# A change to a kernel

A Trainium2 kernel in raw Bass. Each change is traced through the code before it is run; then its result is given, and at the end why.

## The inputs

From the reference program:

~~~python
kernel_name = 'mk_lm_tower_d1_tok_ids512_r4_3669be'
~~~

The reference program's inputs, by name, type and shape:

~~~text
x: int32 [8, 512]
L0_tok_emb_weight: float32 [125, 128]
L0_tok_conv_weight: float32 [128, 1, 2]
L0_attn_init_states: float32 [4, 64]
L0_attn_A: float32 [64, 64]
L0_attn_B: float32 [128, 256]
L0_attn_C: float32 [256, 128]
L0_attn_D: float32 [128, 128]
L0_ffn_ln_g: float32 [128]
L0_ffn_ln_b: float32 [128]
L0_ffn_attn_w: float32 [128, 128]
L0_ffn_attn_b: float32 [128]
L0_ffn_gate_w: float32 [8, 128]
L0_ffn_fc1_w: float32 [8, 512, 128]
L0_ffn_fc1_b: float32 [8, 512]
L0_ffn_fc2_w: float32 [8, 128, 512]
L0_ffn_fc2_b: float32 [8, 128]
L0_ffn_next_w: float32 [128, 128]
L0_ffn_next_b: float32 [128]
~~~

## The kernel

This version passes the check below. Parts that the changes do not touch are left out, as marked.

~~~python
from contextlib import ExitStack
import concourse.bass as bass
import numpy as np
from concourse import mybir
ALU = mybir.AluOpType
ACT = mybir.ActivationFunctionType
AX = mybir.AxisListType
F32 = mybir.dt.float32
BF16 = mybir.dt.bfloat16
F32R = mybir.dt.float32r
I32 = mybir.dt.int32
P = 128
NB = 8
L = 512
T = 16
NCH = L // T
NG = 2
GB = NB // NG
VOC = 125
NH, DH = 4, 64
NP = NH * DH // P
CH = 128
NE, HID = 8, 512
HC = HID // P
TQ = P // NCH
NQ = T // TQ
EXT = T + 1
HALF = L // 2
QMAX = 127.0
EPS = 1e-5
ROUND = 12582912.0
E2 = float(np.exp(np.float32(2.0)))
NS = 2
LEVELS = NCH.bit_length() - 1
HID_SLOTS = 4
CORR_SLOTS = 4
DVE_ROUND = NB - 2
HT_SLOTS = 4
LAG = 4
PA_COLS = dict(a=P, at=P, b=NP * P, init=NP, ln_g=1, ln_b=1, attn_b=1, next_b=1,
               fc1_b=NE * HC, fc2_b=NE)
PC_COLS = dict(ident=P, iota=1)
PB_COLS = dict(nw=CH, c=NP * CH, d=CH, attn=CH)
def spans(cols):
    out, at = {}, 0
    for name, n in cols.items():
        out[name] = slice(at, at + n)
        at += n
    return out, at
PA, PA_N = spans(PA_COLS)
PB, PB_N = spans(PB_COLS)
PC, PC_N = spans(PC_COLS)
def build(nc, ids, rows, emb, conv, pack_a, pack_b, pack_c, sel, fc1, fc2, out):
    with ExitStack() as ctx:
        def sb(name, shape, dt=F32):
            return ctx.enter_context(nc.sbuf_tensor(name, shape, dt))
        def sem(name):
            return ctx.enter_context(nc.semaphore(name))
# ... lines 59 to 64 left out
        with ExitStack() as embedding:
            def sb_embedding(name, shape, dt=F32):
                return embedding.enter_context(nc.sbuf_tensor(name, shape, dt))
# ... lines 68 to 77 left out
        out_p = [out_hi, sb("out_lo", [P, NE, HC * CH], F32R)]
# ... lines 79 to 93 left out
        with ExitStack() as scan_only:
            def sb_scan(name, shape):
                return scan_only.enter_context(nc.sbuf_tensor(name, shape, F32))
# ... lines 97 to 100 left out
        gel = sb("gel", [P, 2, L])
        res = sb("res", [P, 2, L])
# ... lines 103 to 107 left out
        X = sb("X", [P, NG, NP * GB, T, NCH])
        corr = sb("corr", [P, CORR_SLOTS, NP * GB, NCH])
        E = sb("E", [P, NG, NP * GB, NCH])
# ... lines 111 to 115 left out
        mv2 = sb("mv2", [P, NB, NQ, 2])
        sq = sb("sq", [P, 2, 2, NQ])
        rstd2 = sb("rstd2", [P, NB, 2, NQ])
        with ExitStack() as early:
            def sb_early(name, shape, dt=F32):
                return early.enter_context(nc.sbuf_tensor(name, shape, dt))
# ... lines 122 to 131 left out
        xp = sb("xp", [P, NQ * CH])
        hT = sb("hT", [P, HT_SLOTS, L])
        xa = sb("xa", [P, NQ * CH])
        xaT_p = [sb(f"xaT_p{s}", [P, 2, 2, HALF], F32R) for s in range(NS)]
        bank = [ctx.enter_context(nc.psum_tensor(f"bank{n}", [P, 512], F32)) for n in range(8)]
# ... lines 137 to 162 left out
        rstd2_ready, xp_ready = sem("rstd2_ready"), sem("xp_ready")
# ... lines 164 to 167 left out
        fc1_done, hid_ready, o_done, gel_ready = sem("fc1_done"), sem("hid_ready"), sem("o_done"), sem("gel_ready")
# ... lines 169 to 171 left out
        res_ready = sem("res_ready")
        stored = [sem("stored0"), sem("stored1")]
        def powers(n0, n1):
            return pw[:, n0:n1 + 1, :].rearrange("p n m -> p (n m)")
# ... lines 176 to 191 left out
        N_POW = len(prep)
        N_PREP = N_POW + 1
        PARTS = ((0, 0), (1, 0), (0, 1))
        def step_of(n):
            return pw[:, T, :] if n == 0 else pk[:, n, :]
        def ks_src(g, lv):
            return E[:, g, :, 0:NCH - 2 ** lv]
        def ks_dst(g, lv):
            return E[:, g, :, 2 ** lv:NCH]
        def ks_bank(g, lv):
            n = NP * GB * (NCH - 2 ** lv)
            return bank[(2, 6)[g]][:, 0:n].rearrange("p (a k) -> p a k", a=NP * GB)
        def x_step(g, i):
            return X[:, g, :, i, :]
        def expert(b, half):
            return (2 * b + half) % NE
        G0_STEPS = (0, 0, 0, 0, 0, 1, 2, 3, 4, 6)
        U_DVE = (2, 2, 2, 2, 2, 4, 4, 4)
        PREP_ROUND = ((1, 0), (1, 0), (1, 0), (1, 1), (1, 1), (1, 1), (1, 1), (1, 1), (1, 1), (1, 1))
        FUSE_STEPS = (6, 7, 8, 9, 12, 13, 14, 15)
        FUSED_FRONT = len(FUSE_STEPS) * NP // HC
        WITH_SECOND = 8
        PLAN = (
            ("step",), ("step",), ("step",), ("doubling", "fuse"), ("doubling", "fuse"), (), (), (),
            ("doubling", "fuse"), ("doubling", "fuse"), ("doubling",), (),
            ("second",), ("second",), ("second",), ("second",),
            ("second", "second"), ("second", "second"), ("second", "second"), ("second", "second"),
            ("second",), ("second",), ("second",), ("second",))
        def embed_round_steps(b):
            return range(sum(G0_STEPS[:b]), sum(G0_STEPS[:b + 1]))
        def prep_tasks(b, after):
            first = sum(map(sum, PREP_ROUND[:b])) + (PREP_ROUND[b][0] if after else 0)
            return range(first, first + PREP_ROUND[b][after])
        def numbered(plan):
            done, out = dict(step=LEVELS + WITH_SECOND, doubling=0, fuse=FUSED_FRONT, second=0), []
            for names in plan:
                place = []
                for name in names:
                    place.append((name, done[name]))
                    done[name] += 1
                out.append(place)
            assert done == dict(step=T, doubling=LEVELS, fuse=NE, second=T)
            return out
        plan = numbered(PLAN)
        def scan_work(j, n):
            return plan[8 * (j + 3) + n]
        P2_BANKS = ((4, 5, 0, 1), (6, 7))
        def fuse_bank(e):
            return bank[(0 if e < FUSED_FRONT else 4) + e % 2]
        def second_bank(g, i):
            return bank[P2_BANKS[g][i % len(P2_BANKS[g])]][:, 0:NP * GB * NCH]
        def out_bank(b):
            return bank[0 if b >= NB - 3 and (NB - 1 - b) % 2 == 0 else 7]
        def wait_low(engine, part):
            k = part - 8 * DVE_ROUND
            if k < 0:
                engine.wait_ge(hid_lo_ready, part + 1)
            elif k % 2 == 0:
                engine.wait_ge(hid_lo_ready, 8 * DVE_ROUND + k // 2 + 1)
            else:
                engine.wait_ge(hid_lo_dve, k // 2 + 1)
        with nc.Block() as block:
            @block.sync
            def _(sp):
                sp.dma_start(emb_w[:], emb).then_inc(ld_emb, 16)
                sp.dma_start(ids_i[:], ids).then_inc(ld_ids, 16)
                sp.dma_start(rowsel[:].rearrange("r j p -> r (j p)"), rows).then_inc(ld_ids, 16)
                sp.dma_start(pa[:], pack_a).then_inc(ld_pa, 16)
                sp.dma_start(pw[:, 1, :], pack_a[:, PA["a"]]).then_inc(ld_pa, 16)
                sp.dma_start(pb[:], pack_b).then_inc(ld_pb, 16)
                sp.dma_start(fc2_w[:].rearrange("p (e m) -> p e m", e=NE), fc2).then_inc(ld_fc2, 16)
                sp.dma_start(sel_f[:], sel).then_inc(ld_sel, 16)
                sp.dma_start(fc1_w[:], fc1).then_inc(ld_fc1, 16)
                for b in range(NB):
                    sp.wait_ge(res_ready, b + 1)
                    sp.dma_start(out[b], res[:, b % 2, :]).then_inc(stored[b % 2], 16)
                for s in range(2):
                    sp.wait_ge(stored[s], 16 * (NB // 2))
            @block.gpsimd
            def _(pool):
                nc.gpsimd.memset(ones1[:], 1.0).then_inc(pool_const, 1)
                nc.gpsimd.memset(neg_half[:], -0.5).then_inc(pool_const, 1)
                link = [0]
                def chained(ins):
                    link[0] += 1
                    ins.then_inc(pool_link, 1)
                    pool.wait_ge(pool_link, link[0])
                pool.wait_ge(pool_const, 2)
                pool.wait_ge(ld_pa, 32)
                for g in range(NG):
                    for a in range(NP):
                        nc.gpsimd.tensor_copy(E[:, g, a * GB:(a + 1) * GB, 0],
                                              pa[:, PA["init"]][:, a:a + 1].broadcast_to([P, GB])).then_inc(init_ready, 1)
                for b in range(NB):
                    pool.wait_ge(mv1_ready, b + 1)
                    r = rstd1[:, b, :]
                    chained(nc.gpsimd.tensor_scalar(tmp1[:, 0, :], mv1[:, b, :, 1], EPS, None, ALU.add))
                    chained(nc.gpsimd.tensor_tensor(r, tmp1[:, 0, :], neg_half[:, 0:NQ], ALU.pow))
                    chained(nc.gpsimd.tensor_tensor(tmp1[:, 1, :], mv1[:, b, :, 0], r, ALU.mult))
                    nc.gpsimd.tensor_scalar(shift1[:, b, :], tmp1[:, 1, :], -1.0, None, ALU.mult).then_inc(rstd1_ready, 1)
                pool.wait_ge(ld_sel, 16)
                nc.gpsimd.tensor_copy(sel_r[:], sel_f[:]).then_inc(sel_ready, 1)
                for e in range(NE):
                    if e == 0:
                        pool.wait_ge(ld_fc1, 16)
                    s = slice(e * HID, (e + 1) * HID)
                    chained(nc.gpsimd.tensor_copy(fc1_p[0][:, s], fc1_w[:, s]))
                    nc.gpsimd.tensor_tensor(fc1_p[1][:, s], fc1_w[:, s], fc1_p[0][:, s].bitcast(F32),
                                            ALU.subtract).then_inc(fc1_split, 1)
                for j in range(-3, NB):
                    for n in range(8):
                        if 0 <= j < DVE_ROUND or (j >= DVE_ROUND and n % 2 == 0):
                            m, (half, c) = 8 * j + n, divmod(n, HC)
                            pool.wait_ge(hid_ready, m + 1)
                            if j >= 1:
                                pool.wait_ge(o_done, 2 * (j - 1) + half + 1)
                            nc.gpsimd.tensor_tensor(hid_p[1][:, half, c, :], hid_f[:, m % HID_SLOTS, :],
                                                    hid_p[0][:, half, c, :].bitcast(F32),
                                                    ALU.subtract).then_inc(hid_lo_ready, 1)
                        if j < 0:
                            for what, i in scan_work(j, n):
                                if what == "doubling":
                                    pool.wait_ge(ks_copied, i + 1)
                                    nc.gpsimd.tensor_tensor(ks_dst(1, i), ks_dst(1, i), corr[:, i % 2, :, 2 ** i:NCH],
                                                            ALU.add).then_inc(ks_ready[1], 1)
                                if what == "second":
                                    pool.wait_ge(corr_ready, i + 1)
                                    nc.gpsimd.tensor_tensor(x_step(1, i), x_step(1, i), corr[:, i % CORR_SLOTS],
                                                            ALU.add).then_inc(x2_ready[1], 1)
                        b = j + 2
                        if n == 3 and 0 <= b < NB:
                            pool.wait_ge(v2_ready, b + 1)
                            nc.gpsimd.tensor_tensor(rstd2[:, b, :, :].rearrange("p s q -> p (s q)"),
                                                    sq[:, b % 2, :, :].rearrange("p s q -> p (s q)"), neg_half[:],
                                                    ALU.pow).then_inc(rstd2_ready, 1)
            @block.scalar
            def _(act):
                act.dma_start(conv_w[:], conv[0:1, :].broadcast_to([P, 2 * CH])).then_inc(ld_conv, 16)
                act.dma_start(pc[:], pack_c).then_inc(ld_pc, 16)
                act.wait_ge(pool_const, 1)
                nc.scalar.activation(warm[:], ones1[0:1, 0:1], ACT.Gelu)
                def copy_out_prep(t):
                    act.wait_ge(prep_done, t + 1)
                    src = bank[4 + t % 2]
                    if t < N_POW:
                        dst = prep[t][0]
                        nc.scalar.activation(dst, src[:, 0:dst.shape[1]], ACT.Copy).then_inc(prep_ready, 1)
                    else:
                        nc.scalar.activation(attn_m[:], src[:, P:P + CH], ACT.Copy)
                        nc.scalar.activation(attn_c[:], src[:, 0:1], ACT.Identity, bias=pa[:, PA["attn_b"]])
                        nc.scalar.activation(out_c[:], src[:, 1:1 + NE], ACT.Identity,
                                             bias=pa[:, PA["next_b"]]).then_inc(prep_ready, 1)
                def copy_fused(e):
                    act.wait_ge(fused_done, e + 1)
                    nc.scalar.activation(out_p[0][:, e, :], fuse_bank(e)[:], ACT.Copy).then_inc(fused_ready, 1)
                def copy_step(g, i):
                    for a in range(NP):
                        act.wait_ge(step_done[g], NP * i + a + 1)
                        src = bank[6 + a][:, 0:GB * NCH].rearrange("p (b k) -> p b k", k=NCH)
                        s = slice(a * GB, (a + 1) * GB)
                        nc.scalar.activation(X[:, g, s, i, :], src, ACT.Copy).then_inc(x_ready[g], 1)
                        if i == T - 1:
                            nc.scalar.activation(E[:, g, s, 1:NCH], src[:, :, 0:NCH - 1],
                                                 ACT.Copy).then_inc(ends_ready[g], 1)
                act.wait_ge(ld_pa, 32)
                for b in range(NB + 2):
                    if b < NB:
                        act.wait_ge(gat_done, b + 1)
                        if b == 0:
                            act.wait_ge(tab_ready, 1)
                        nc.scalar.activation(h[:, b, :], bank[2][:], ACT.Relu, scale=scale_h[:]).then_inc(h_ready, 1)
                    for t in prep_tasks(b, 0):
                        copy_out_prep(t)
                    if b >= 2:
                        act.wait_ge(u_t_done, b - 1)
                        nc.scalar.activation(uT[:, b - 2, :, :].rearrange("p i k -> p (i k)"), bank[3][:],
                                             ACT.Copy).then_inc(uT_ready, 1)
                    for t in prep_tasks(b, 1):
                        copy_out_prep(t)
                    if 1 <= b <= NB and U_DVE[b - 1] < NQ:
                        act.wait_ge(rstd1_ready, b)
                        if b == 1:
                            act.wait_ge(h_ready, 1)
                        if b >= 3:
                            act.wait_ge(u_t_done, b - 2)
                        for q in range(U_DVE[b - 1], NQ):
                            s = slice(q * CH, (q + 1) * CH)
                            last = nc.scalar.activation(u[:, (b - 1) % 2, s], h[:, b - 1, s], ACT.Identity,
                                                        scale=rstd1[:, b - 1, q:q + 1], bias=shift1[:, b - 1, q:q + 1])
                        last.then_inc(u_act_ready, 1)
                    for i in embed_round_steps(b):
                        copy_step(0, i)
                for t in range(sum(map(sum, PREP_ROUND)), N_PREP):
                    copy_out_prep(t)
                for lv in range(LEVELS):
                    copy_step(1, lv)
                for i in range(LEVELS, LEVELS + WITH_SECOND):
                    copy_step(1, i)
                def gelu_out(j):
                    act.wait_ge(o_done, 2 * j + 2)
                    if j >= 2:
                        act.wait_ge(res_ready, j - 1)
                    for half in range(2):
                        e = expert(j, half)
                        s = slice(half * HALF, (half + 1) * HALF)
                        last = nc.scalar.activation(gel[:, j % 2, s], out_bank(j)[:, s], ACT.Gelu,
                                                    bias=out_c[:, e:e + 1])
                    last.then_inc(gel_ready, 1)
                for j in range(-3, NB):
                    for n in range(8):
                        if j < 0:
                            for what, i in scan_work(j, n):
                                if what == "step":
                                    copy_step(1, i)
                                if what == "second":
                                    act.wait_ge(p2_done[1], i + 1)
                                    if i == 0:
                                        act.wait_ge(ks_ready[1], LEVELS)
                                    if i >= CORR_SLOTS:
                                        act.wait_ge(x2_ready[1], i + 1 - CORR_SLOTS)
                                    nc.scalar.activation(corr[:, i % CORR_SLOTS], second_bank(1, i).rearrange(
                                        "p (a k) -> p a k", k=NCH), ACT.Copy).then_inc(corr_ready, 1)
                                if what == "fuse":
                                    copy_fused(i)
                                if what == "doubling":
                                    act.wait_ge(ks_done[1], i + 1)
                                    if i >= 2:
                                        act.wait_ge(ks_ready[1], i - 1)
                                    nc.scalar.activation(corr[:, i % 2, :, 2 ** i:NCH], ks_bank(1, i),
                                                         ACT.Copy).then_inc(ks_copied, 1)
                        if n == LAG - 1 and j >= 1:
                            gelu_out(j - 1)
                        if j >= 0:
                            m, (half, c) = 8 * j + n, divmod(n, HC)
                            act.wait_ge(fc1_done, m + 1)
                            if m >= HID_SLOTS:
                                wait_low(act, m - HID_SLOTS)
                            if j >= 1:
                                act.wait_ge(o_done, 2 * (j - 1) + half + 1)
                            e = expert(j, half)
                            bias = pa[:, PA["fc1_b"]][:, e * HC + c:e * HC + c + 1]
# ... lines 433 to 440 left out
                        if n == 2 and b < NB:
                            act.wait_ge(rt_done, b + 1)
                            if b >= 2:
                                act.wait_ge(R_done, 2 * (b - 1))
                            nc.scalar.activation(r_T[:, b % 2, :], bank_rt, ACT.Copy).then_inc(rT_ready, 1)
                        b = j + 1
                        if n == 2 and 0 <= b < NB:
                            act.wait_ge(xa_t_done, b + 1)
                            if b >= 2:
                                act.wait_ge(fc1_done, 8 * (b - 1))
                            nc.scalar.activation(
                                xaT_p[0][:, b % 2, :, :].rearrange("p s (i k) -> p s i k", i=T),
# ... lines 453 to 455 left out
                        if n == 4 and 0 <= b < NB:
                            act.wait_ge(h_t_done, b + 1)
                            if b >= HT_SLOTS:
                                act.wait_ge(res_ready, b + 1 - HT_SLOTS)
                            nc.scalar.activation(hT[:, b % HT_SLOTS, :], bank[4][:], ACT.Copy).then_inc(hT_ready, 1)
                gelu_out(NB - 1)
            @block.vector
            def _(dve):
                link = [0]
                def chained(ins):
                    link[0] += 1
                    ins.then_inc(dve_link, 1)
                    dve.wait_ge(dve_link, link[0])
# ... lines 469 to 472 left out
                chained(nc.vector.tensor_reduce(scale_c[:], conv_w[:], AX.X, ALU.max, apply_absolute_value=True))
                nc.vector.tensor_scalar(scale_c[:], scale_c[:], 1.0 / QMAX, None, ALU.mult).then_inc(scale_c_ready, 1)
                dve.wait_ge(amax_t_done, 1)
                nc.vector.tensor_reduce(amax_row[:], bank[6][0:1, 0:VOC], AX.X, ALU.max).then_inc(amax_row_ready, 1)
                dve.wait_ge(scale_c_ready, 1)
                chained(nc.vector.reciprocal(inv_c[:], scale_c[:]))
                chained(nc.vector.tensor_scalar(q_c[:], conv_w[:], inv_c[:], None, ALU.mult))
                nc.vector.tensor_scalar(q_c[:], q_c[:], ROUND, -ROUND, ALU.add, ALU.add).then_inc(q_c_ready, 1)
                dve.wait_ge(ld_ids, 32)
                nc.vector.tensor_scalar(ids_b[:], ids_i[:], -1.0, float(VOC - 1), ALU.max, ALU.min).then_inc(ids_ready, 1)
# ... lines 483 to 492 left out
                nc.vector.tensor_tensor(scale_h[:], scale_e[:], scale_c[:], ALU.mult)
                nc.vector.tensor_tensor(tab[:, 1], prod[:], tab[:, 0], ALU.subtract).then_inc(tab_ready, 1)
                def one_hot(b):
                    for s in range(2):
                        n = 2 * b + s
                        dve.wait_ge(idb_done, n + 1)
                        if b >= 2:
                            dve.wait_ge(gat_done, b - 1)
                        w = EXT * NCH // 2
                        nc.vector.tensor_scalar(onehot[:, b % 2, s * w:(s + 1) * w], bank[n % 2][0:VOC, 0:w],
                                                pc[0:VOC, PC["iota"]], None, ALU.is_equal).then_inc(oh_ready, 1)
                def statistics(b, st, st_ready, mv, mv_ready):
                    for q in range(NQ):
                        last = nc.vector.bn_stats(st[:, b % 2, q, :], h[:, b, q * CH:(q + 1) * CH])
                    last.then_inc(st_ready, 1)
                    dve.wait_ge(st_ready, b + 1)
                    for q in range(NQ):
                        last = nc.vector.bn_aggr(mv[:, b, q, :], st[:, b % 2, q, :])
                    last.then_inc(mv_ready, 1)
# ... lines 512 to 532 left out
                nc.vector.tensor_scalar(attn_g[:], pb[:, PB["attn"]], pa[:, PA["ln_g"]], None,
                                        ALU.mult).then_inc(attn_g_ready, 1)
                dve.wait_ge(ld_pc, 16)
                nc.vector.tensor_scalar(centre[:], ident, -1.0 / CH, None, ALU.add).then_inc(centre_ready, 1)
                def ks_add(lv):
                    dve.wait_ge(ks_done[0], lv + 1)
                    nc.vector.tensor_tensor(ks_dst(0, lv), ks_dst(0, lv), ks_bank(0, lv), ALU.add).then_inc(ks_ready[0], 1)
                def p2_add(i):
                    dve.wait_ge(p2_done[0], i + 1)
                    src = second_bank(0, i).rearrange("p (a k) -> p a k", k=NCH)
                    nc.vector.tensor_tensor(x_step(0, i), x_step(0, i), src, ALU.add).then_inc(x2_ready[0], 1)
                def fused_lo(e):
                    dve.wait_ge(fused_ready, e + 1)
                    nc.vector.tensor_tensor(out_p[1][:, e, :], fuse_bank(e)[:], out_p[0][:, e, :].bitcast(F32),
                                            ALU.subtract).then_inc(fused_lo_ready, 1)
                dve.wait_ge(gat_done, NB)
                dve.wait_ge(rstd1_ready, NB)
                dve.wait_ge(u_t_done, NB)
                for e in range(FUSED_FRONT):
                    dve.wait_ge(fused_done, e + 1)
                    nc.vector.tensor_copy(out_p[0][:, e, :], fuse_bank(e)[:]).then_inc(fused_ready, 1)
                    fused_lo(e)
                for lv in range(LEVELS):
# ... lines 556 to 558 left out
                def scan_part(j, places):
                    for n in places:
                        for what, i in scan_work(j, n):
                            if what == "fuse":
                                fused_lo(i)
                def high_parts(j, places):
                    if DVE_ROUND <= j < NB:
                        for n in places:
                            half, c = divmod(n, HC)
                            m = 8 * j + n
                            dve.wait_ge(full_ready, m + 1 - 8 * DVE_ROUND)
                            dve.wait_ge(o_done, 2 * (j - 1) + half + 1)
                            nc.vector.tensor_copy(hid_p[0][:, half, c, :],
                                                  hid_f[:, m % HID_SLOTS, :]).then_inc(hid_ready, 1)
                            if n % 2 == 1:
                                dve.wait_ge(hid_ready, m + 1)
                                nc.vector.tensor_tensor(hid_p[1][:, half, c, :], hid_f[:, m % HID_SLOTS, :],
                                                        hid_p[0][:, half, c, :].bitcast(F32),
                                                        ALU.subtract).then_inc(hid_lo_dve, 1)
                for j in range(-3, NB + 1):
                    b = j + 1
                    if 0 <= b < NB:
                        dve.wait_ge(attn_done, b + 1)
                        dve.wait_ge(xp_ready, b + 1)
                        if b >= 1:
                            dve.wait_ge(xa_t_done, b)
                        for q in range(NQ):
                            s = slice(q * CH, (q + 1) * CH)
                            last = nc.vector.scalar_tensor_tensor(
                                out=xa[:, s], in0=bank[4][:, s], scalar=rstd2[:, b, 1, q:q + 1],
                                in1=xp[:, s], op0=ALU.mult, op1=ALU.add)
                        last.then_inc(xa_ready, 1)
                    if j < 0:
                        scan_part(j, [0])
                    b = j + 3
                    if b < NB:
# ... lines 595 to 597 left out
                                amax[:, b % 2, :, 2 * a:2 * a + 2],
                                bank[a][:].rearrange("p (q n d) -> p q n d", q=NQ, n=2), AX.X, ALU.max,
                                apply_absolute_value=True)
                        last.then_inc(amax_ready, 1)
                        dve.wait_ge(amax_ready, b + 1)
                        chained(nc.vector.reciprocal(rcp[:, b % 2, :],
                                                     amax[:, b % 2, :, :].rearrange("p q n -> p (q n)")))
                        if b >= 2:
                            dve.wait_ge(rt_done, b - 1)
                        hi = r_s[:, b % 2, 0, :]
                        chained(nc.vector.tensor_scalar(hi.bitcast(F32R), rcp[:, b % 2, :], E2, None, ALU.mult))
                        nc.vector.scalar_tensor_tensor(out=r_s[:, b % 2, 1, :], in0=rcp[:, b % 2, :], scalar=E2,
                                                       in1=hi, op0=ALU.mult, op1=ALU.subtract).then_inc(rs_ready, 1)
                    if j < 0:
                        scan_part(j, [1])
                    b = j + 1
                    if 0 <= b < NB:
                        dve.wait_ge(xaT_ready, b + 1)
                        if b >= 2:
                            dve.wait_ge(fc1_done, 8 * (b - 1))
                        for half in range(2):
                            view = "p (i k) -> p i k"
                            last = nc.vector.scalar_tensor_tensor(
                                out=xaT_p[1][:, b % 2, half, :].rearrange(view, i=T),
                                in0=bank[3][:].rearrange("p (i s k) -> p s i k", i=T, s=2)[:, half],
                                scalar=attn_c[:],
                                in1=xaT_p[0][:, b % 2, half, :].bitcast(F32).rearrange(view, i=T),
                                op0=ALU.add, op1=ALU.subtract)
                        last.then_inc(xaT_lo_ready, 1)
                    b = j + 2
                    if 0 <= b < NB:
                        dve.wait_ge(y_done, b + 1)
                        nc.vector.tensor_tensor(h[:, b, :], h[:, b, :], bank[2][:], ALU.add).then_inc(h2_ready, 1)
                        dve.wait_ge(h2_ready, b + 1)
                        statistics(b, st2, st2_ready, mv2, mv2_ready)
                        if b >= 2:
                            dve.wait_ge(rstd2_ready, b - 1)
                        dve.wait_ge(mv2_ready, b + 1)
                        v, t = mv2[:, b, :, 1], sq[:, b % 2]
                        nc.vector.tensor_scalar(t[:, 0, :], v, EPS, None, ALU.add)
                        nc.vector.tensor_scalar(t[:, 1, :], v, 1.0 + EPS, EPS * EPS, ALU.mult,
                                                ALU.add).then_inc(v2_ready, 1)
                    if j < 0:
                        scan_part(j, [2])
                    high_parts(j, range(0, 4))
                    b = j + 3
                    if b < NB:
                        g, bb = divmod(b, GB)
                        if b == 0:
                            dve.wait_ge(fc1_split, NE)
                        for a in range(NP):
                            dve.wait_ge(R_done, 2 * b + a + 1)
                            if b >= 2:
                                dve.wait_ge(y_done, b - 1)
                            nc.vector.tensor_tensor(xh[:, b % 2, a, :],
                                                    X[:, g, a * GB + bb, :, :].rearrange("p i k -> p (i k)"),
                                                    bank[a][:], ALU.mult).then_inc(xh_ready, 1)
                    if j < 0:
                        scan_part(j, [3, 4, 5])
                    high_parts(j, range(4, 6))
                    if j >= 1:
                        o = j - 1
                        dve.wait_ge(gel_ready, o + 1)
                        dve.wait_ge(hT_ready, o + 1)
                        if o >= 2:
                            dve.wait_ge(stored[o % 2], 16 * (o // 2))
                        view = "p (s i k) -> p s i k"
                        nc.vector.tensor_tensor(res[:, o % 2, :].rearrange(view, s=2, i=T),
                                                gel[:, o % 2, :].rearrange(view, s=2, i=T),
                                                hT[:, o % HT_SLOTS, :].rearrange("p (i s k) -> p s i k", s=2, i=T),
                                                ALU.add).then_inc(res_ready, 1)
                    b = j + 2
                    if 0 <= b < NB:
                        dve.wait_ge(rstd2_ready, b + 1)
                        for q in range(NQ):
                            s = slice(q * CH, (q + 1) * CH)
                            last = nc.vector.tensor_scalar(xp[:, s], h[:, b, s], mv2[:, b, q, 0:1],
                                                           rstd2[:, b, 0, q:q + 1], ALU.subtract, ALU.mult)
                        last.then_inc(xp_ready, 1)
                    if j < 0:
                        scan_part(j, [6, 7])
                    high_parts(j, range(6, 8))
            @block.tensor
            def _(pe):
                mm = nc.tensor.matmul
                def prepare(t):
                    if t >= 2:
                        pe.wait_ge(prep_ready, t - 1)
                    dst = bank[4 + t % 2]
                    if t < N_POW:
                        out_, lhs, rhs, need = prep[t]
                        if need > max(t - 1, 0):
                            pe.wait_ge(prep_ready, need)
                        last = mm(dst[:, 0:out_.shape[1]], lhs, rhs, start=True, stop=True)
                    else:
                        pe.wait_ge(ld_pb, 16)
                        mm(dst[:, 0:1], pb[:, PB["attn"]], pa[:, PA["ln_b"]], start=True, stop=True)
                        mm(dst[:, 1:1 + NE], pb[:, PB["nw"]], pa[:, PA["fc2_b"]], start=True, stop=True)
                        pe.wait_ge(centre_ready, 1)
                        pe.wait_ge(attn_g_ready, 1)
                        last = mm(dst[:, P:P + CH], centre[:], attn_g[:], start=True, stop=True)
                    last.then_inc(prep_done, 1)
                def fuse_piece(e, c):
# ... lines 701 to 713 left out
                def fuse(e):
                    for c in range(HC):
                        fuse_piece(e, c)
                def spread_ids(b):
                    for s in range(2):
                        n = 2 * b + s
                        if n >= 2:
                            pe.wait_ge(oh_ready, n - 1)
                        mm(bank[n % 2][:, 0:EXT * NCH // 2], rowsel[:, n, :], ids_b[:], start=True,
                           stop=True).then_inc(idb_done, 1)
                def gather(b):
                    pe.wait_ge(oh_ready, 2 * b + 2)
                    if b >= 1:
                        pe.wait_ge(h_ready, b)
                    for q in range(NQ):
                        for n, (tap, part) in enumerate([(0, 0), (0, 1), (1, 0), (1, 1)]):
                            at = (q * TQ + tap) * NCH
                            last = mm(bank[2][:, q * CH:(q + 1) * CH], onehot[:, b % 2, at:at + P], tab[:, part, tap, :],
                                      start=(n == 0), stop=(n == 3))
                    last.then_inc(gat_done, 1)
                def transpose_u(b):
                    pe.wait_ge(u_ready, b + 1)
                    pe.wait_ge(u_act_ready, sum(n < NQ for n in U_DVE[:b + 1]))
                    if b >= 1:
                        pe.wait_ge(uT_ready, b)
                    for q in range(NQ):
                        s = slice(q * CH, (q + 1) * CH)
                        last = nc.tensor.transpose(bank[3][:, s], u[:, b % 2, s], ident)
                    last.then_inc(u_t_done, 1)
                def scan_step(g, i):
                    if i == 0:
                        pe.wait_ge(uT_ready, GB * (g + 1))
                    w = GB * NCH
                    for a in range(NP):
                        if i >= 1:
                            pe.wait_ge(x_ready[g], NP * (i - 1) + a + 1)
                        elif g == 1:
                            pe.wait_ge(ends_ready[0], a + 1)
                        last = mm(bank[6 + a][:, 0:w], pa[:, PA["b"]][:, a * P:(a + 1) * P],
                                  uT[:, g * GB:(g + 1) * GB, i, :], start=True, stop=(i == 0))
                        if i >= 1:
                            last = mm(bank[6 + a][:, 0:w], a1, X[:, g, a * GB:(a + 1) * GB, i - 1, :],
                                      start=False, stop=True)
                        last.then_inc(step_done[g], 1)
                        if g == 0 and i in FUSE_STEPS:
                            fuse_piece(*divmod(FUSE_STEPS.index(i) * NP + a, HC))
                def ks_step(g, lv):
                    if lv == 0:
                        pe.wait_ge(init_ready, NG * NP)
                        pe.wait_ge(ends_ready[g], NP)
                        pe.wait_ge(prep_ready, N_POW)
                        pe.wait_ge(h_ready, NB)
                    else:
                        pe.wait_ge(ks_ready[g], lv)
                    mm(ks_bank(g, lv), step_of(lv), ks_src(g, lv), start=True, stop=True).then_inc(ks_done[g], 1)
                def second_pass(g, i):
                    if i == 0:
                        pe.wait_ge(ks_ready[g], LEVELS)
                        pe.wait_ge(prep_ready, N_PREP)
                        pe.wait_ge(fused_lo_ready, FUSED_FRONT)
                        pe.wait_ge(ends_ready[g], NP)
                    if i >= len(P2_BANKS[g]):
                        pe.wait_ge((x2_ready[0], corr_ready)[g], i + 1 - len(P2_BANKS[g]))
                    mm(second_bank(g, i), a1 if i == 0 else pw[:, i + 1, :],
                       E[:, g, :, :].rearrange("p a k -> p (a k)"), start=True, stop=True).then_inc(p2_done[g], 1)
                pe.wait_ge(ld_pc, 16)
# ... lines 780 to 782 left out
                pe.wait_ge(amax_row_ready, 1)
                mm(bank[7][:, 0:1], ones1[:], amax_row[:], start=True, stop=True).then_inc(amax_bc_done, 1)
                pe.wait_ge(ids_ready, 1)
                spread_ids(0)
                spread_ids(1)
                pe.wait_ge(ld_pa, 32)
                for b in range(NB + 2):
                    if b == 0:
                        pe.wait_ge(tab_ready, 1)
                    if b < NB:
                        gather(b)
                    if b + 2 < NB:
                        spread_ids(b + 2)
                    for t in prep_tasks(b, 0):
                        prepare(t)
                    if b >= 2:
                        transpose_u(b - 2)
                    for t in prep_tasks(b, 1):
                        prepare(t)
                    for i in embed_round_steps(b):
                        scan_step(0, i)
                for t in range(sum(map(sum, PREP_ROUND)), N_PREP):
                    prepare(t)
                for lv in range(LEVELS):
                    ks_step(0, lv)
                    scan_step(1, lv)
                for i in range(T):
                    second_pass(0, i)
                    if (i + 1) % (T // WITH_SECOND) == 0:
                        scan_step(1, LEVELS + i // (T // WITH_SECOND))
                def transpose_x(b):
                    g, bb = divmod(b, GB)
                    pe.wait_ge(x2_ready[g], T)
                    for a in range(NP):
                        if b >= 1:
                            pe.wait_ge(xh_ready, 2 * (b - 1) + a + 1)
                        for q in range(NQ):
                            last = nc.tensor.transpose(bank[a][:, q * P:(q + 1) * P],
                                                       X[:, g, a * GB + bb, q * TQ:(q + 1) * TQ, :].rearrange("p i k -> p (i k)"),
                                                       ident)
                        last.then_inc(xt_done, 1)
                def transpose_r(b):
                    pe.wait_ge(rs_ready, b + 1)
                    if b == 0:
                        pe.wait_ge(uT_ready, NB)
                    else:
                        pe.wait_ge(rT_ready, b)
                    if b >= 3:
                        pe.wait_ge(xaT_lo_ready, b - 2)
                    nc.tensor.transpose(bank_rt, r_s[:, b % 2, :, :].rearrange("p s n -> p (s n)"),
                                        ident).then_inc(rt_done, 1)
                def spread_r(b):
                    pe.wait_ge(rT_ready, b + 1)
                    pe.wait_ge(sel_ready, 1)
                    pe.wait_ge(amax_ready, b + 1)
                    for a in range(NP):
                        for q in range(NQ):
                            n = q * NP + a
                            last = mm(bank[a][:, q * P:(q + 1) * P], sel_r[:, n * P:(n + 1) * P], r_T[:, b % 2, :],
                                      start=True, stop=True)
                        last.then_inc(R_done, 1)
# ... lines 844 to 857 left out
                def transpose_h(b):
                    pe.wait_ge(h2_ready, b + 1)
                    if b == 0:
                        pe.wait_ge(fused_lo_ready, NE - 1)
                    else:
                        pe.wait_ge(xa_ready, b)
                    for q in range(NQ):
                        s = slice(q * CH, (q + 1) * CH)
                        last = nc.tensor.transpose(bank[4][:, s], h[:, b, s], ident)
                    last.then_inc(h_t_done, 1)
                def attn(b):
                    pe.wait_ge(hT_ready, b + 1)
                    for q in range(NQ):
                        s = slice(q * CH, (q + 1) * CH)
                        last = mm(bank[4][:, s], hT[:, b % HT_SLOTS, s], attn_m[:], start=True, stop=True)
                    last.then_inc(attn_done, 1)
                def transpose_xa(b):
                    pe.wait_ge(xa_ready, b + 1)
                    pe.wait_ge(rT_ready, min(b + 3, NB))
                    for q in range(NQ):
                        s = slice(q * CH, (q + 1) * CH)
                        last = nc.tensor.transpose(bank[3][:, s], xa[:, s], ident)
                    last.then_inc(xa_t_done, 1)
                def fc1_part(b, n):
# ... lines 882 to 892 left out
                    elif before >= 0:
                        pe.wait_ge(hid_ready, before + 1)
                    for k, (w, m) in enumerate(PARTS):
                        if n == 0 and m == 1:
                            pe.wait_ge(xaT_lo_ready, b + 1)
                        last = mm(bank[5 + n % 2][:, 0:HALF], fc1_p[w][:, e * HID + c * P:e * HID + (c + 1) * P],
                                  xaT_p[m][:, b % 2, half, :], start=(k == 0), stop=(k == len(PARTS) - 1))
                    last.then_inc(fc1_done, 1)
                def out_part(part):
                    b, n = divmod(part, 8)
                    half, c = divmod(n, HC)
                    e = expert(b, half)
                    if n == 0:
                        if b == NB - 3:
                            pe.wait_ge(xh_ready, NP * NB)
                        if b >= NB - 3:
                            pe.wait_ge(gel_ready, b - 1)
                        elif b >= 1:
                            pe.wait_ge(gel_ready, b)
                    pe.wait_ge(hid_ready, part + 1)
                    for k, (w, m) in enumerate(PARTS):
                        if m == 1:
                            wait_low(pe, part)
                        last = mm(out_bank(b)[:, half * HALF:(half + 1) * HALF], out_p[w][:, e, c * CH:(c + 1) * CH],
                                  hid_p[m][:, half, c, :], start=(c == 0 and k == 0),
                                  stop=(c == HC - 1 and k == len(PARTS) - 1))
                    if c == HC - 1:
                        last.then_inc(o_done, 1)
                def fill(j, n):
                    if j < 0:
                        for what, i in scan_work(j, n):
                            if what == "fuse":
                                fuse(i)
                            else:
                                {"step": scan_step, "doubling": ks_step, "second": second_pass}[what](1, i)
                    else:
                        if n == LAG - 1 and j >= 1:
                            out_part(8 * j + n - LAG)
                        fc1_part(j, n)
                        if n != LAG - 1 and 8 * j + n >= LAG:
                            out_part(8 * j + n - LAG)
                for j in range(-3, NB):
# ... lines 935 to 964 left out
def kernel(x, L0_tok_emb_weight, L0_tok_conv_weight, L0_attn_init_states, L0_attn_A, L0_attn_B, L0_attn_C,
# ... lines 966 to 972 left out
    before = np.full((NB, 1, NCH), -1, ids.dtype)
    before[:, 0, 1:] = ids[:, T - 1, :-1]
    ids = np.concatenate([before, ids], 1).reshape(2 * NB, EXT * NCH // 2)
    def diag(a):
        out = np.zeros((P, P), a.dtype)
        out[:DH, :DH] = a
        out[DH:, DH:] = a
        return out
    A = f(L0_attn_A)
# ... lines 982 to 1003 left out
    args = {n: nc.dram_tensor(f"in_{n}", a.shape, mybir.dt.from_np(a.dtype), kind="ExternalInput").ap()
            for n, a in arrays.items()}
    out = nc.dram_tensor("out", (NB, P, L), F32, kind="ExternalOutput").ap()
# ... lines 1007 to 1011 left out
~~~

## The check

Each version is built for the chip and then run in the instruction-level simulator with its race detector on. The run must end, and the outputs must be finite and agree with the reference within bounds. A version can fail by a data race, a semaphore race, a deadlock, NaN or inf, wrong values, a read of memory that it has not written, or a refusal by the build. The simulator fills memory that was never written with NaN and refuses most reads of bytes that still belong to an earlier tile.

## Change 1, to the kernel above

~~~diff
--- before.py
+++ after.py
@@ -207,7 +207,7 @@
             return (2 * b + half) % NE
         G0_STEPS = (0, 0, 0, 0, 0, 1, 2, 3, 4, 6)
         U_DVE = (2, 2, 2, 2, 2, 4, 4, 4)
-        PREP_ROUND = ((1, 0), (1, 0), (1, 0), (1, 1), (1, 1), (1, 1), (1, 1), (1, 1), (1, 1), (1, 1))
+        PREP_ROUND = ((1, 0), (1, 0), (1, 0), (1, 1), (1, 1), (2, 1), (1, 1), (1, 1), (1, 1), (1, 1))
         FUSE_STEPS = (6, 7, 8, 9, 12, 13, 14, 15)
         FUSED_FRONT = len(FUSE_STEPS) * NP // HC
         WITH_SECOND = 8
@@ -219,6 +219,7 @@
             ("second",), ("second",), ("second",), ("second",))
         def embed_round_steps(b):
             return range(sum(G0_STEPS[:b]), sum(G0_STEPS[:b + 1]))
+        assert sum(map(sum, PREP_ROUND)) == N_PREP
         def prep_tasks(b, after):
             first = sum(map(sum, PREP_ROUND[:b])) + (PREP_ROUND[b][0] if after else 0)
             return range(first, first + PREP_ROUND[b][after])
@@ -262,11 +263,15 @@
                 sp.dma_start(fc2_w[:].rearrange("p (e m) -> p e m", e=NE), fc2).then_inc(ld_fc2, 16)
                 sp.dma_start(sel_f[:], sel).then_inc(ld_sel, 16)
                 sp.dma_start(fc1_w[:], fc1).then_inc(ld_fc1, 16)
-                for b in range(NB):
+                for b in range(NB - 1):
                     sp.wait_ge(res_ready, b + 1)
                     sp.dma_start(out[b], res[:, b % 2, :]).then_inc(stored[b % 2], 16)
-                for s in range(2):
-                    sp.wait_ge(stored[s], 16 * (NB // 2))
+                for half in range(2):
+                    b, s = NB - 1, slice(half * HALF, (half + 1) * HALF)
+                    sp.wait_ge(res_ready, NB + half)
+                    sp.dma_start(out[b][:, s], res[:, b % 2, s]).then_inc(stored[b % 2], 16)
+                sp.wait_ge(stored[0], 16 * (NB // 2))
+                sp.wait_ge(stored[1], 16 * (NB // 2 + 1))
             @block.gpsimd
             def _(pool):
                 nc.gpsimd.memset(ones1[:], 1.0).then_inc(pool_const, 1)
@@ -381,22 +386,25 @@
                         last.then_inc(u_act_ready, 1)
                     for i in embed_round_steps(b):
                         copy_step(0, i)
-                for t in range(sum(map(sum, PREP_ROUND)), N_PREP):
-                    copy_out_prep(t)
                 for lv in range(LEVELS):
                     copy_step(1, lv)
                 for i in range(LEVELS, LEVELS + WITH_SECOND):
                     copy_step(1, i)
                 def gelu_out(j):
-                    act.wait_ge(o_done, 2 * j + 2)
+                    last_batch = j == NB - 1
+                    if not last_batch:
+                        act.wait_ge(o_done, 2 * j + 2)
                     if j >= 2:
                         act.wait_ge(res_ready, j - 1)
                     for half in range(2):
+                        if last_batch:
+                            act.wait_ge(o_done, 2 * j + half + 1)
                         e = expert(j, half)
                         s = slice(half * HALF, (half + 1) * HALF)
                         last = nc.scalar.activation(gel[:, j % 2, s], out_bank(j)[:, s], ACT.Gelu,
                                                     bias=out_c[:, e:e + 1])
-                    last.then_inc(gel_ready, 1)
+                        if last_batch or half == 1:
+                            last.then_inc(gel_ready, 1)
                 for j in range(-3, NB):
                     for n in range(8):
                         if j < 0:
@@ -610,6 +618,7 @@
                                                        in1=hi, op0=ALU.mult, op1=ALU.subtract).then_inc(rs_ready, 1)
                     if j < 0:
                         scan_part(j, [1])
+                    high_parts(j, range(0, 2))
                     b = j + 1
                     if 0 <= b < NB:
                         dve.wait_ge(xaT_ready, b + 1)
@@ -639,7 +648,7 @@
                                                 ALU.add).then_inc(v2_ready, 1)
                     if j < 0:
                         scan_part(j, [2])
-                    high_parts(j, range(0, 4))
+                    high_parts(j, range(2, 4))
                     b = j + 3
                     if b < NB:
                         g, bb = divmod(b, GB)
@@ -661,19 +670,16 @@
                         dve.wait_ge(hT_ready, o + 1)
                         if o >= 2:
                             dve.wait_ge(stored[o % 2], 16 * (o // 2))
-                        view = "p (s i k) -> p s i k"
-                        nc.vector.tensor_tensor(res[:, o % 2, :].rearrange(view, s=2, i=T),
-                                                gel[:, o % 2, :].rearrange(view, s=2, i=T),
-                                                hT[:, o % HT_SLOTS, :].rearrange("p (i s k) -> p s i k", s=2, i=T),
-                                                ALU.add).then_inc(res_ready, 1)
-                    b = j + 2
-                    if 0 <= b < NB:
-                        dve.wait_ge(rstd2_ready, b + 1)
-                        for q in range(NQ):
-                            s = slice(q * CH, (q + 1) * CH)
-                            last = nc.vector.tensor_scalar(xp[:, s], h[:, b, s], mv2[:, b, q, 0:1],
-                                                           rstd2[:, b, 0, q:q + 1], ALU.subtract, ALU.mult)
-                        last.then_inc(xp_ready, 1)
+                        halves = [slice(0, 1), slice(1, 2)] if o == NB - 1 else [slice(0, 2)]
+                        for n, s in enumerate(halves):
+                            if n == 1:
+                                dve.wait_ge(gel_ready, NB + 1)
+                            view = "p (s i k) -> p s i k"
+                            nc.vector.tensor_tensor(
+                                res[:, o % 2, :].rearrange(view, s=2, i=T)[:, s],
+                                gel[:, o % 2, :].rearrange(view, s=2, i=T)[:, s],
+                                hT[:, o % HT_SLOTS, :].rearrange("p (i s k) -> p s i k", s=2, i=T)[:, s],
+                                ALU.add).then_inc(res_ready, 1)
                     if j < 0:
                         scan_part(j, [6, 7])
                     high_parts(j, range(6, 8))
@@ -801,8 +807,6 @@
                         prepare(t)
                     for i in embed_round_steps(b):
                         scan_step(0, i)
-                for t in range(sum(map(sum, PREP_ROUND)), N_PREP):
-                    prepare(t)
                 for lv in range(LEVELS):
                     ks_step(0, lv)
                     scan_step(1, lv)
~~~

### Trace

**Step 1. The hunks in order.**
- `PREP_ROUND` round 5 goes from (1, 1) to (2, 1). This touches banks 4/5, `prep_done` and `prep_ready`.
- A new assert compares `sum(map(sum, PREP_ROUND))` with `N_PREP`.
- SP: the last batch is stored in two halves, with `res_ready` waits `NB + half` and final waits on `stored[0]` and `stored[1]`.
- ACT: the trailing `copy_out_prep` loop is removed.
- ACT: `gelu_out` for the last batch waits on `o_done` per half and increments `gel_ready` per half.
- DVE: `high_parts(j, range(0, 4))` becomes `range(0, 2)`, placed before the `xaT_p[1]` block, and `range(2, 4)` at the old place.
- DVE: the residual add is split for `o == NB - 1`. The block after it, with `wait_ge(rstd2_ready, b + 1)`, the writes of `xp` and the increment of `xp_ready`, disappears.
- PE: the trailing `prepare` loop is removed.

**Step 2. The preparation count.** The old sum is 3·1 + 7·2 = 17 and the new one is 18. `N_PREP = N_POW + 1`, and `prep` is built in lines left out, so whether 18 equals `N_PREP` is not decided by printed lines. The same file had a trailing `range(17, N_PREP)` on both ACT and PE, which fits one leftover task. If so, round 5 runs first = sum of rounds 0–4 = 3 + 4 = 7, giving tasks 7 and 8, then 9 after. Rounds 6–9 cover 10 to 17. Both engines call `prep_tasks` at the same points, so the indices agree. `prepare(8)` waits `prep_ready >= 7`, which ACT reaches with task 6; task 9 waits for 8, reached by task 7. Nothing here blocks.

**Step 3. Early last task.** Should task 17 be the last, it now runs in round 9 and waits for `ld_pb`, `centre_ready` and `attn_g_ready`. The DVE increments for these come before its `wait_ge(gat_done, NB)`. Could DVE be stuck on something PE gives later? The printed part shows `attn_g` after the embedding statistics, with lines 512–532 left out. `gat_done` and `u_t_done` needs there come from PE rounds up to 9, where `transpose_u(7)` runs before `prep_tasks(9, 1)`. No printed line forms a cycle.

**Step 4. SP counters.** `res_ready` receives 1 for each of batches 0–6, then two more, ending at 9. SP waits 1..7, then 8 and 9. `stored[0]` gets batches 0, 2, 4, 6 = 64 = 16·4. `stored[1]` gets 1, 3, 5 = 48, plus 32 = 80 = 16·5. The two last DMAs share `stored[1]`, yet its only later wait is for the full 80, so a mixed partial count cannot mislead it. DVE's wait of 48 for o = 7 comes before either half is released. The counts close.

**Step 5. `gel_ready` counters.** Batches 0–6 give 7, the last gives 8 and 9. DVE waits `o + 1` = 8 and then `NB + 1` = 9. PE's largest wait is `b - 1` = 6 for b = 7. The slices `[:, s]` act on the s dimension of the four-dimensional views, so half 0 writes columns 0–255 of `res`, matching SP's first slice.

**Step 6. Does the last-half gelu share a bank with PE?** For j = 7, `out_bank(7)` is bank 0, as (8 − 1 − 7) % 2 == 0. PE increments `o_done` to 15 at part 59, then issues parts 60–63 into `bank[0]` columns 256–511. ACT now waits only for 15 and reads `bank[0]` columns 0–255. Before, it waited for 16. Nothing else orders the read against parts 60–63. The Trainium skill's PSUM page says a TensorE write and a ScalarE read in the same bank and quadrant collide even at disjoint columns. This is a real fault of kind B, provided execution gets to the last batch.

**Step 7. The moved high parts.** For j = 6, n = 0 and 1 wait `full_ready` 1 and 2, and `o_done >= 11`. ACT's full values need `fc1_done` 49 and 50, whose operand `xaT_p[1]` for batch 6 was written in iteration j = 5. `o_done` 11 comes from part 43, issued in PE's `fill(5, 7)`. Neither depends on the DVE block that now follows, as far as printed lines show; part of `fc1_part` is left out. At j = 8 `high_parts` does nothing.

**Step 8. The removed `xp` block.** Who now writes `xp` and raises `xp_ready`? Its producer was:
`last.then_inc(xp_ready, 1)` after `nc.vector.tensor_scalar(xp[:, s], ...)`, with b = j + 2. The diff adds no replacement on any queue. The declaration `xp_ready = sem("xp_ready")` remains, and the consumer at the top of the DVE loop is untouched:
`dve.wait_ge(xp_ready, b + 1)`.
The old producer raised exactly one per batch, which satisfied exactly `b + 1`. Printed Pool, ACT and PE code never increments it.

**Step 9. Running the DVE loop.** j = −3: b = −2, the top block is skipped; `xh`, `amax` for batch 0 proceed. j = −2: b = −1, skipped; statistics for batch 0 are made, and formerly the first `xp` with them. This was not at j = −3, since b = −1 there. j = −1: b = 0, DVE waits `attn_done >= 1`, then `xp_ready >= 1`. The value is 0 and stays 0. DVE halts for ever here.

**Step 10. Consequences.** `xa_ready` is never raised, so PE's `transpose_xa(0)` waits on 1 without end. `xaT_ready`, `fc1_done` and `res_ready` never follow, and SP remains at `wait_ge(res_ready, 1)`. The read of unwritten `xp` in the scalar-tensor-tensor lies behind the wait, so that read is not reached. The bank 0 collision of step 6 belongs to the last batch and is also not reached.

**Step 11. Weighing.** The lost `xp_ready` increment stops the kernel on every schedule in iteration j = −1. The bank collision would come much later. The only competitor earlier is the assert on `N_PREP`, whose right-hand side is not printed but is consistent with 18. The forecast is a deadlock.

Verdict before the run: it deadlocks (chance of passing: 2 in 100).

### Result

The version deadlocked.

~~~text
DeadlockException: Deadlock detected!
simulate(): machine quiescent with 24 timeline(s) still parked — deadlock:
  core 0 I-1398: parked on SemWait { wait: SyncWait { sync_type: semaphore, id: 168, ant_name: Some("xp_ready"), wait_mode: sem_ge_imm, wait_value: Some(1), wait_reg: None }, receive_overhead_ns: 7 }
  core 0 I-215: parked on SemWait { wait: SyncWait { sync_type: semaphore, id: 142, ant_name: Some("corr_ready"), wait_mode: sem_ge_imm, wait_value: Some(11), wait_reg: None }, receive_overhead_ns: 35 }
[cut]
~~~

## Trying a fix

Steps 8 and 9 found it: the Vector wait `xp_ready >= 1` is parked because its producer was deleted. Pool's parked `corr_ready >= 11` follows; the list is cut. Restore the block. Step 6's hidden bank 0 collision needs a separate bank for the last half.

~~~diff
--- before.py
+++ after.py
@@ -242,5 +242,7 @@
         def second_bank(g, i):
             return bank[P2_BANKS[g][i % len(P2_BANKS[g])]][:, 0:NP * GB * NCH]
-        def out_bank(b):
+        def out_bank(b, half=0):
+            if b == NB - 1 and half == 1:
+                return bank[1]
             return bank[0 if b >= NB - 3 and (NB - 1 - b) % 2 == 0 else 7]
         def wait_low(engine, part):
@@ -402,5 +404,5 @@
                         e = expert(j, half)
                         s = slice(half * HALF, (half + 1) * HALF)
-                        last = nc.scalar.activation(gel[:, j % 2, s], out_bank(j)[:, s], ACT.Gelu,
+                        last = nc.scalar.activation(gel[:, j % 2, s], out_bank(j, half)[:, s], ACT.Gelu,
                                                     bias=out_c[:, e:e + 1])
                         if last_batch or half == 1:
@@ -681,4 +683,12 @@
                                 hT[:, o % HT_SLOTS, :].rearrange("p (i s k) -> p s i k", s=2, i=T)[:, s],
                                 ALU.add).then_inc(res_ready, 1)
+                    b = j + 2
+                    if 0 <= b < NB:
+                        dve.wait_ge(rstd2_ready, b + 1)
+                        for q in range(NQ):
+                            s = slice(q * CH, (q + 1) * CH)
+                            last = nc.vector.tensor_scalar(xp[:, s], h[:, b, s], mv2[:, b, q, 0:1],
+                                                           rstd2[:, b, 0, q:q + 1], ALU.subtract, ALU.mult)
+                        last.then_inc(xp_ready, 1)
                     if j < 0:
                         scan_part(j, [6, 7])
@@ -918,5 +928,5 @@
                         if m == 1:
                             wait_low(pe, part)
-                        last = mm(out_bank(b)[:, half * HALF:(half + 1) * HALF], out_p[w][:, e, c * CH:(c + 1) * CH],
+                        last = mm(out_bank(b, half)[:, half * HALF:(half + 1) * HALF], out_p[w][:, e, c * CH:(c + 1) * CH],
                                   hid_p[m][:, half, c, :], start=(c == 0 and k == 0),
                                   stop=(c == HC - 1 and k == len(PARTS) - 1))
~~~

The restored block raises `xp_ready` once per batch before each wait. Parts 60 to 63 now write bank 1 while the first gelu reads bank 0; PE's earlier `xh_ready >= NP * NB` covers the last printed reads of bank 1. The remaining risk is an unprinted use of bank 1 or an order in left-out lines that the moved high parts break. The printed counts close, so a pass is likely. Chance of passing: 88 in 100.

The patched version passed the check.

The run confirms that the version ends with right values and no reported race; it was not run on a chip. The restored block cures the deadlock, and every other part of the change is kept. The bank hunk follows from the code, but no run tested it alone, so it is not proven.

## Why change 1 failed

The code gives the deciding rule: a wait for 1 needs an increment. Before the change, the block after the residual add supplied it at j = -2, one iteration before the wait, together with the data in `xp`. A chip would hang too; the Trainium skill's page on debugging hangs names unsatisfiable semaphore waits as a cause.

The trace in hindsight. The forecast was right. Steps 8 and 9 decided it and hold. Steps 2, 3, 7 and 8 lean on left-out lines. The result settles step 2: the build got past the assert, so `N_PREP` is 18. Step 10 is false where it places PE at `transpose_xa(0)`. That function also waits for `rT_ready` 3, so in the working kernel PE must issue `transpose_r(2)` before it. `transpose_r(2)` waits for `rs_ready` 3, which Vector would raise only after the wait where it is parked. PE is therefore parked there or earlier; the call sites are not printed, so the exact place is open.

Step 6's second fault recounts correctly: `o_done` 15 comes with part 59, and parts 60 to 63 still write bank 0. The deadlock kept the failing run from reaching it. The patched version does not have it, since `return bank[1]` moves the last batch's second half out of bank 0.

To carry over. When an edit rewrites one block and a neighbouring block vanishes with it, list each semaphore the vanished block incremented and look for a remaining producer for every wait on it. When a wait is split by halves, check also whether the access released early falls in a PSUM bank and quadrant that another engine is still using.
